# A change to a kernel

A Trainium2 kernel in raw Bass. Each change is traced through the code before it is run; then its result is given, and at the end why.

## The inputs

From the reference program:

~~~python
kernel_name = 'mk_adj_resnorm_d2_adj_r2_7dd7e8'
~~~

The reference program's inputs, by name, type and shape:

~~~text
x: float32 [64, 128, 128]
adj: float32 [64, 128, 128]
nodemask: float32 [64, 128]
L0_gnn_W1: float32 [5, 128, 256]
L0_gnn_b1: float32 [5, 256]
L0_gnn_W2: float32 [5, 256, 128]
L0_gnn_b2: float32 [5, 128]
L0_gnn_fusion_w: float32 [5]
L1_gnn_weight: float32 [5, 128, 128]
L1_gnn_w_ih: float32 [384, 128]
L1_gnn_w_hh: float32 [384, 128]
L1_gnn_b_ih: float32 [384]
L1_gnn_b_hh: float32 [384]
~~~

## The kernel

This version passes the check below. Parts that the changes do not touch are left out, as marked.

~~~python
import concourse.bass as bass
from concourse import mybir
from contextlib import ExitStack
B, N, D = 64, 128, 128
GROUPS = [list(range(25)), [0, 1, 2, 3, 4, 5, 6, 7, 8], [0, 9, 10, 11, 12, 13, 14],
          [6, 7, 8, 12, 13, 14], [3, 4, 5, 9, 10, 11]]
NG = len(GROUPS)
FN = 25
NP = 32
PACK = 128 // NP
HID = 256
HC = HID // 128
LAYERS = 5
GATES = 3 * D
EPS = 1e-5
CB = 16
CHUNKS = B // CB
SB = 4
SLOTS = CB // SB
# ... lines 20 to 22 left out
TILES = [(0, 4, b) for b in range(0, CB, 4)] + [(1, 8, 0), (1, 8, 8)] + [(g, 16, 0) for g in (2, 3, 4)]
NT = len(TILES)
ROWS = [len(GROUPS[g]) * k for g, k, _ in TILES]
TA = [t for t in range(NT) if TILES[t][0] == 0]
TB = [t for t in range(NT) if TILES[t][0] != 0]
OFF = {}
for half in (TA, TB):
    at = 0
    for t in half:
        OFF[t] = at
        at += ROWS[t]
COLS_A, COLS_B = sum(ROWS[t] for t in TA), sum(ROWS[t] for t in TB)
def runs(nodes):
    out = []
    for i, v in enumerate(nodes):
        if out and v == out[-1][1] + out[-1][2]:
            out[-1][2] += 1
        else:
            out.append([i, v, 1])
    return [tuple(r) for r in out]
# ... lines 43 to 53 left out
        self.enter = coming if layer_of(k + 2) == 0 and coming < B // SB else None
        self.feed = self.out == "step" or self.enter is not None
        self.left = visit_of(k - 2) if self.out == "leave" else None
        self.turned = None if self.out != "step" else (k - 2) // PER * (PER - SLOTS) + (k - 2) % PER
class Plan:
    ADJ, Y, HA, HB, SA, SB, OA, OB, GATHER, BACK, REST = 2, 3, 4, 5, 6, 7, 7, 8, 9, 10, (12, 13)
# ... lines 60 to 65 left out
HALVES = (range(SB // 2), range(SB // 2, SB))
EVERY = range(SB)
# ... lines 68 to 71 left out
    return None if c is None or w.i not in Plan.STATS1 else c * SLOTS + Plan.STATS1[w.i]
# ... lines 73 to 80 left out
def build(nc, x, adj, nodemask, W1, b1, W2, b2, fusion_w, weight, w_ih, w_hh, b_ih, b_hh, out):
    f32, f32r = mybir.dt.float32, mybir.dt.float32r
    ALU, ACT, AX = mybir.AluOpType, mybir.ActivationFunctionType, mybir.AxisListType
    ctx = ExitStack()
    with ctx:
        ctx.enter_context(nc.allow_non_contiguous_dma(reason="small rows of the adjacency"))
        def sb(name, shape, dt=f32):
            return ctx.enter_context(nc.sbuf_tensor(name, shape, dt))
        def sem(name):
            return ctx.enter_context(nc.semaphore(name))
        xn = sb("xn", [128, B, D])
        an = sb("an", [128, B, N])
# ... lines 93 to 103 left out
        wh = sb("wh", [128, 2, GATES], f32r)
        wf = sb("wf", [128, LAYERS, 2, GATES], f32r)
        ident = sb("ident", [128, 128])
        w1 = sb("w1", [128, NG, HID])
        w2 = sb("w2", [128, NG, HC, D])
        rows = sb("rows", [NG * HC + NG + 6, 128])
        biasc = sb("biasc", [128, NG * HC + NG + 6])
        maskr = sb("maskr", [B, N])
        maskc = sb("maskc", [128, B])
# ... lines 113 to 118 stand in the diff
        member = sb("member", [128, NT, FN])
        unit = sb("unit", [128, NT, FN])
# ... lines 121 to 134 left out
        ha = sb("ha", [128, HC, COLS_A])
        hb = sb("hb", [128, HC, COLS_B])
        fused = sb("fused", [128, CB * NP])
        part = sb("part", [128, COLS_B])
        wir = rg[:, 0, 0:GATES].rearrange("p (c d) -> p c d", c=3)
        whr = rg[:, 1, 0:GATES].rearrange("p (c d) -> p c d", c=3)
        wl = zg[:].rearrange("p o (l d) -> p (o l) d", d=D)[:, 0:LAYERS, :]
        wlt = cg[:].rearrange("p o (l d) -> p (o l) d", d=D)[:, 0:LAYERS, :]
        wit = ng[:, 0, 0:GATES]
        st1, ag1 = sb("st1", [128, SLOTS, SB, 6]), sb("ag1", [128, SLOTS, SB, 2])
        rs1, nm1 = sb("rs1", [128, SLOTS, SB]), sb("nm1", [128, SLOTS, SB])
        st2, ag2 = sb("st2", [128, SLOTS, SB, 6]), sb("ag2", [128, SLOTS, SB, 2])
# ... lines 147 to 155 stand in the diff
        def b1c(g, c):
# ... lines 157 to 168 stand in the diff
        prep_c, deg_ok, pow_ok, am_ok, bda_ok, bdb_ok = map(sem, ("prep_c", "deg_ok", "pow_ok", "am_ok", "bda_ok", "bdb_ok"))
        t_ps, y_ps, h_ps, s_ps, o_ps, f_ps = map(sem, ("t_ps", "y_ps", "h_ps", "s_ps", "o_ps", "f_ps"))
        na_ok, nb_ok, ya_ok, yb_ok, ha_ok, hb0_ok, hb1_ok, sa_ok, sb_ok, oa_ok, ob_ok, x_ok, a_ok = map(sem, (
            "na_ok", "nb_ok", "ya_ok", "yb_ok", "ha_ok", "hb0_ok", "hb1_ok", "sa_ok", "sb_ok", "oa_ok", "ob_ok", "x_ok", "a_ok"))
        r_ps, i_ps, z_ps, T_ps, X_ps, F_ps, G_ps = map(sem, ("r_ps", "i_ps", "z_ps", "T_ps", "X_ps", "F_ps", "G_ps"))
        r_ok, z_ok, n_ok, t1_ok, c_ok, d_ok, e_ok, h_ok = map(sem, ("r_ok", "z_ok", "n_ok", "t1_ok", "c_ok", "d_ok", "e_ok", "h_ok"))
        hi_ok, lo_ok, nat_ok, ghi_ok, glo_ok = map(sem, ("hi_ok", "lo_ok", "nat_ok", "ghi_ok", "glo_ok"))
        bn1, ln1_st, ln1_rs, ln1_ok, sum_ok, bn2, ln2_st, ln2_rs, ln2_ok, out_ok = map(sem, (
            "bn1", "ln1_st", "ln1_rs", "ln1_ok", "sum_ok", "bn2", "ln2_st", "ln2_rs", "ln2_ok", "out_ok"))
        gathered, dev1, dev2, ln1_dve, ln1_pool, hT_ok = map(sem, (
            "gathered", "dev1", "dev2", "ln1_dve", "ln1_pool", "hT_ok"))
        block = ctx.enter_context(nc.Block())
        def tile_rows(dram, c, t):
            g, k, b0 = TILES[t]
            for i, v, n in runs(GROUPS[g]):
                yield i * k, n * k, dram[c * CB + b0:c * CB + b0 + k, v:v + n, :].rearrange("k n d -> n k d")
        def load_adj_rows(eng, c, tiles, done):
            for t in tiles:
                for r0, n, src in tile_rows(adj, c, t):
                    eng.dma_start(ac[r0:r0 + n, c, t, :], src[:, :, 0:FN]).then_inc(done, 16)
        def load_x_rows(eng, c, tiles, done):
# ... lines 190 to 224 stand in the diff
            def leave(visit):
                sp.wait_ge(ln2_ok, visit + 1)
                b = visit * SB
                sp.dma_start(out[b:b + SB, :, :].rearrange("b n d -> n b d"), xn[:, b:b + SB, :]).then_inc(out_ok, 16)
            for c in range(2, CHUNKS):
                sp.wait_ge(y_ps, 2 * c)
# ... lines 231 to 237 left out
        def counter(eng, signal):
            n = [0]
            def link(ins):
                n[0] += 1
                ins.then_inc(signal, 1)
                eng.wait_ge(signal, n[0])
            return link
        @block.gpsimd
        def _(pool):
            link = counter(pool, pool_c)
            nc.gpsimd.memset(ac[:, 0], 0.0).then_inc(ac_zero, 1)
            link(nc.gpsimd.memset(ident[:], 0.0))
# ... lines 250 to 260 stand in the diff
            def spread(c):
                pool.wait_ge(am_ok, c + 1)
# ... lines 263 to 269 left out
                for t0, nt, pieces in ((4, 2, [(0, 0, 1, 9)]), (6, 1, [(0, 0, 1, 1), (1, 9, 1, 6)]),
# ... lines 271 to 273 left out
                    for i, v, s, n in pieces:
                        src = a_t[:, :, v:v + n] if s == 1 else a_t[:, 0, v:v + 12].rearrange("p (s m) -> p s m", s=2)[:, :, 0:n]
                        a = nt * s
                        d = bdb[0:r, o + i * k:o + i * k + a * n * k].rearrange("p (a m k) -> p a m k", a=a, k=k)
                        last = nc.gpsimd.tensor_tensor(
                            d, src.unsqueeze(3).to_broadcast([r, a, n, k]),
# ... lines 280 to 304 stand in the diff
            def deviation(ag, rs, nm, done, visit):
                nc.gpsimd.tensor_scalar(rs, ag[:, :, 1], EPS, 1.0, ALU.add, ALU.mult).then_inc(done, 1)
                nc.gpsimd.tensor_scalar(nm, ag[:, :, 0], -1.0, 0.0, ALU.mult, ALU.add).then_inc(done, 1)
                pool.wait_ge(done, 3 * visit + 1)
                nc.gpsimd.tensor_tensor(rs, rs, minus_half[:, 0:SB], ALU.pow).then_inc(done, 1)
                pool.wait_ge(done, 3 * visit + 3)
                return nc.gpsimd.tensor_tensor(nm, nm, rs, ALU.mult)
            def deviation1(visit):
                pool.wait_ge(ln1_st, visit + 1)
                o = visit % SLOTS
                deviation(ag1[:, o], rs1[:, o], nm1[:, o], dev1, visit).then_inc(ln1_rs, 1)
            def deviation2(visit):
                pool.wait_ge(ln2_st, visit + 1)
                o = visit % SLOTS
# ... lines 319 to 343 stand in the diff
                    deviation2(stats2(w))
                if c is not None and w.i in Plan.ONES:
# ... lines 346 to 349 left out
                    spread(w.sg + 2)
            for visit in range((CHUNKS - 1) * SLOTS, B // SB):
# ... lines 352 to 368 stand in the diff
            def adjacency(c):
                act.wait_ge(t_ps, 2 * c + 1)
# ... lines 371 to 375 left out
            def neighbours(c):
                act.wait_ge(y_ps, 2 * c + 1)
                nc.scalar.copy(ya[:], banks(c)["y"][0][:, 0:COLS_A]).then_inc(ya_ok, 1)
            def hidden_a(c):
                for h in range(HC):
                    act.wait_ge(h_ps, 4 * c + 1 + h)
                    nc.scalar.activation(ha[:, h, :], banks(c)["ha"][h][:, 0:COLS_A], ACT.Relu, bias=b1c(0, h)).then_inc(ha_ok, 1)
# ... lines 383 to 397 left out
            def output_b(c):
                act.wait_ge(o_ps, 2 * c + 2)
                for g in range(1, NG):
                    a, b = group_cols(g)
                    nc.scalar.activation(part[:, a:b], banks(c)["o"][1][:, a:b], ACT.Relu, bias=fb2[:, g:g + 1],
                                         scale=fw[:, g:g + 1]).then_inc(ob_ok, 1)
            def norm1(visit, some=EVERY):
                o = visit % SLOTS
                if 0 in some:
                    act.wait_ge(ln1_rs, visit + 1)
# ... lines 408 to 414 stand in the diff
                if 0 in some:
                    act.wait_ge(ln2_rs, visit + 1)
                for q in some:
                    yq = xn[:, visit * SB + q, :]
# ... lines 419 to 448 stand in the diff
            def state(visit, bank):
                if visit < SLOTS:
                    act.wait_ge(lo_ok, visit + 1)
                else:
                    act.wait_ge(X_ps, visit + 1)
                nc.scalar.copy(hT[:, visit % SLOTS, :], bank[:]).then_inc(hT_ok, 1)
            def aggregated(m, bank):
                act.wait_ge(G_ps, m + 1)
                nc.scalar.copy(ghi[:, m % SLOTS, :], bank[:]).then_inc(ghi_ok, 1)
# ... lines 458 to 465 stand in the diff
                c = next_chunk(w)
                if c is not None:
# ... lines 468 to 479 left out
                    if w.i == Plan.OB:
                        output_b(c)
# ... lines 482 to 487 stand in the diff
                    norm1(visit, some)
                for visit, some in apply2(w):
                    norm2(visit, some)
                if w.enter is not None and k >= 2:
                    state(w.enter, PL)
# ... lines 493 to 510 stand in the diff
            for visit in range((CHUNKS - 1) * SLOTS, B // SB):
                norm2(visit)
        @block.vector
# ... lines 514 to 519 stand in the diff
            for t, (g, k, _) in enumerate(TILES):
                for i, v, n in runs(GROUPS[g]):
# ... lines 522 to 527 left out
            def degrees(c):
# ... lines 529 to 531 left out
                if c == 0:
                    dve.wait_ge(ac_in[c], 16 * n_runs(SP_ADJ))
# ... lines 534 to 541 stand in the diff
                TT(flat, ac[:, c].rearrange("p t m -> p (t m)"), member[:].rearrange("p t m -> p (t m)"),
                   ALU.mult).then_inc(prep_c, 1)
                dve.wait_ge(prep_c, 6 * c + 1)
                TT(flat, flat, unit[:].rearrange("p t m -> p (t m)"), ALU.add).then_inc(prep_c, 1)
                dve.wait_ge(prep_c, 6 * c + 2)
                nc.vector.reduce_sum(deg[:], am[:], AX.X).then_inc(prep_c, 1)
                dve.wait_ge(prep_c, 6 * c + 3)
                TS(zero[:], deg[:], 0.0, None, ALU.is_equal).then_inc(prep_c, 1)
# ... lines 550 to 552 left out
            def scaled(c):
                dve.wait_ge(pow_ok, c + 1)
                dve.wait_ge(prep_c, 6 * c + 5)
                TT(dinv[:, c, :], dinv[:, c, :], zero[:], ALU.mult).then_inc(prep_c, 1)
                dve.wait_ge(prep_c, 6 * c + 6)
                some = am[:, len(TA) if c == 0 else 0:NT, :]
                factors = dinv[:, c, len(TA) if c == 0 else 0:NT]
                TT(some, some, factors.unsqueeze(2).to_broadcast(some.shape), ALU.mult).then_inc(am_ok, 1)
                if c == 0:
                    for t in TA:
                        k, r, o = TILES[t][1], ROWS[t], OFF[t]
                        last = STT(bda[0:r, o:o + r].rearrange("p (m k) -> p m k", k=k),
                                   am[0:r, t, :].unsqueeze(2).to_broadcast([r, FN, k]), dinv[0:r, c, t:t + 1],
                                   ksel[k][0:r, :].unsqueeze(1).to_broadcast([r, FN, k]), ALU.mult, ALU.mult)
                    last.then_inc(bda_ok, 1)
# ... lines 568 to 573 left out
            def neighbours(c):
                dve.wait_ge(y_ps, 2 * c + 2)
                nc.vector.tensor_copy(yb[:], banks(c)["y"][1][:, 0:COLS_B]).then_inc(yb_ok, 1)
            def hidden_b0(c):
                dve.wait_ge(h_ps, 4 * c + 3)
                for g in range(1, NG):
                    a, b = group_cols(g)
                    last = TS(hb[:, 0, a:b], banks(c)["hb"][0][:, a:b], b1c(g, 0), 0.0, ALU.add, ALU.max)
                last.then_inc(hb0_ok, 1)
# ... lines 583 to 585 left out
            def second_b2(c):
                dve.wait_ge(s_ps, 3 * c + 3)
                bank = banks(c)["s"][2]
# ... lines 589 to 608 stand in the diff
                    rows_q = banks(c)["f"][q * NP:q * NP + FN, :].rearrange("p (t d) -> p t d", d=D)
# ... lines 610 to 616 stand in the diff
                dve.wait_ge(bn1, visit + 1)
                for q in EVERY:
# ... lines 619 to 625 stand in the diff
                dve.wait_ge(ln1_rs, visit + 1)
                for q in some:
# ... lines 628 to 630 left out
            def lo_state(m, source=None):
                dve.wait_ge(hi_ok, m + 1)
                TT(hlo[:, m % SLOTS, :], hT[:, m % SLOTS, :] if source is None else source[:], hhi[:, m % SLOTS, :],
                   ALU.subtract).then_inc(lo_ok, 1)
            def lo_neighbours(m, bank):
                dve.wait_ge(ghi_ok, m + 1)
                TT(glo[:, m % SLOTS, :], bank[:], ghi[:, m % SLOTS, :], ALU.subtract).then_inc(glo_ok, 1)
# ... lines 638 to 649 left out
            def norm2(visit):
# ... lines 651 to 655 left out
                dve.wait_ge(bn2, visit + 1)
                for q in EVERY:
# ... lines 658 to 695 stand in the diff
                c = next_chunk(w)
                if c is not None:
# ... lines 698 to 716 left out
                    norm2(stats2(w))
                if w.sg + 2 < CHUNKS and w.i == Plan.DEGREES:
# ... lines 719 to 724 stand in the diff
                dve.wait_ge(t1_ok, k + 1)
                TT(cg[:, p, :], cg[:, p, :], PI[:], ALU.add).then_inc(c_ok, 1)
# ... lines 727 to 736 stand in the diff
            final = B // SB - 1
# ... lines 738 to 745 left out
        def _(pe):
            MM, TR = nc.tensor.matmul, nc.tensor.transpose
            pe.wait_ge(ident_ok, 1)
            def fused_weights(l):
                MM(P[WF_BANKS[l]][:, 0:GATES], wlt[:, l, :], wit, start=True, stop=True).then_inc(prep_f, 1)
            def adjacency(c):
                for half, bd, bank, ready in ((TA, bda, banks(c)["adj"][0], bda_ok), (TB, bdb, banks(c)["adj"][1], bdb_ok)):
                    pe.wait_ge(ready, c + 1)
                    for t in half:
                        r, o = ROWS[t], OFF[t]
# ... lines 756 to 765 stand in the diff
                    last.then_inc(y_ps, 1)
            def hidden_a(c):
                pe.wait_ge(ya_ok, c + 1)
                if c:
                    pe.wait_ge(yb_ok, c + 1)
                for h in range(HC):
                    MM(banks(c)["ha"][h][:, 0:COLS_A], w1[:, 0, h * 128:(h + 1) * 128], ya[:], start=True, stop=True).then_inc(h_ps, 1)
# ... lines 773 to 815 left out
            def back(c):
                pe.wait_ge(gathered, ADDS * (c + 1))
                for t in range(CB // PACK):
                    last = TR(banks(c)["f"][:, t * D:(t + 1) * D], fused[:, t * 128:(t + 1) * 128], ident[:])
                last.then_inc(f_ps, 1)
# ... lines 821 to 862 stand in the diff
                return last
            def aggregate(m, bank, src):
                b = visit_of(m) * SB
                for q in range(SB):
                    last = MM(bank[:, q * N:(q + 1) * N], src(q), an[:, b + q, :], start=True, stop=True)
                last.then_inc(G_ps, 1)
            def product(bank, w, g, xhi, xlo, start, stop):
                cols = slice(g * D, (g + 1) * D)
                MM(bank[:], w[:, 0, cols], xhi, start=start, stop=False)
                MM(bank[:], w[:, 0, cols], xlo, start=False, stop=False)
                return MM(bank[:], w[:, 1, cols], xhi, start=False, stop=stop)
# ... lines 874 to 891 stand in the diff
                pe.wait_ge(hi_ok, k + 1)
                pe.wait_ge(lo_ok, k + 1)
# ... lines 894 to 897 left out
                    pe.wait_ge(t1_ok, k)
# ... lines 899 to 904 stand in the diff
                    if w.i == Plan.ADJ:
                        if c == 1:
                            pe.wait_ge(lo_ok, SLOTS)
# ... lines 908 to 914 stand in the diff
                    if w.i == Plan.HA:
                        hidden_a(c)
# ... lines 917 to 926 left out
                        output_b(c)
# ... lines 928 to 935 stand in the diff
                        pe.wait_ge(sum_ok, visit_of(k - 3) + 1)
                    turn(PT, lambda q: hT[:, w.old, q * 128:(q + 1) * 128]).then_inc(T_ps if w.out == "step" else F_ps, 1)
                if w.enter is not None and k >= 2:
                    pe.wait_ge(ob_ok, (NG - 1) * (w.enter // SLOTS + 1))
                    pe.wait_ge(hi_ok, k + 2)
                    pe.wait_ge(hT_ok, w.enter)
                    enter(w.enter, PL)
                pe.wait_ge(ghi_ok, k + 1)
                pe.wait_ge(glo_ok, k + 1)
                xhi, xlo = ghi[:, s, :], glo[:, s, :]
                wl_now = wf[:, w.l]
                product(PR, wl_now, 0, xhi, xlo, False, True).then_inc(r_ps, 1)
                if k:
                    pe.wait_ge(c_ok, k)
# ... lines 950 to 965 stand in the diff
                        aggregate(k + 2, PG, lambda q: nat[:, w.old, q, :])
            for k, bank in ((WINDOWS - 2, PT), (WINDOWS - 1, PL)):
# ... lines 968 to 988 left out
~~~

## The check

Each version is built for the chip and then run in the instruction-level simulator with its race detector on. The run must end, and the outputs must be finite and agree with the reference within bounds. A version can fail by a data race, a semaphore race, a deadlock, NaN or inf, wrong values, a read of memory that it has not written, or a refusal by the build. The simulator fills memory that was never written with NaN and refuses most reads of bytes that still belong to an earlier tile.

## Change 1, to the kernel above

~~~diff
--- before.py
+++ after.py
@@ -113,6 +113,8 @@
         gb = sb("gb", [128, 2])
         fw = sb("fw", [128, NG])
         fmx = sb("fmx", [128, 1])
+        spare = sb("spare", [128, 1])
+        euler = sb("euler", [128, NG])
         fsum = sb("fsum", [128, 1])
         fb2 = sb("fb2", [128, NG])
         ac = sb("ac", [128, CHUNKS, NT, FN])
@@ -147,9 +149,10 @@
         rs2, nm2 = sb("rs2", [128, SLOTS, SB]), sb("nm2", [128, SLOTS, SB])
         P = [ctx.enter_context(nc.psum_tensor(f"p{i}", [128, 512], f32)) for i in range(8)]
         PR, PH, PZ, PI, PT, PG, PL, PM = P
-        WF_BANKS = (1, 0, 5, 7, 2)
-        ALONE = dict(adj=(P[4], P[5]), y=(P[6], P[7]), ha=(P[0], P[3]), hb=(P[4], P[5]), s=(P[6], P[7], P[0]),
-                     o=(P[3], P[4]), f=P[3])
+        WF_BANKS = (3, 4, 5, 6, 7)
+        ALONE = dict(adj=(P[0], P[2]), y=(P[4], P[5]), ha=(P[0], P[2]), hb=(P[1], P[3]), s=(P[6], P[7], P[4]),
+                     o=(P[5], P[0]))
+        BACK0 = (P[3], P[4], P[7], P[2])
         SHARED = dict(adj=(PL, PM), y=(PL, PM), ha=(PL, PM), hb=(PL, PM), s=(PL, PM, PL), o=(PM, PL), f=PM)
         def banks(c):
             return SHARED if c else ALONE
@@ -157,12 +160,14 @@
             return biasc[:, g * HC + c:g * HC + c + 1]
         BI = NG * HC + NG
         bin_, bhn = biasc[:, BI + 2:BI + 3], biasc[:, BI + 5:BI + 6]
-        gates_in, fw_in, w_in, mask_in, wl_in, w1_in, w2_in, xt_in, xt_pool_in, xa_in = map(sem, (
-            "gates_in", "fw_in", "w_in", "mask_in", "wl_in", "w1_in", "w2_in", "xt_in", "xt_pool_in", "xa_in"))
+        wir_in, whr_in, fw_in, w_in, mask_in, wl_in, w1_in, w2_in, xt_in, xta_in, xt_pool_in, xa_in = map(sem, (
+            "wir_in", "whr_in", "fw_in", "w_in", "mask_in", "wl_in", "w1_in", "w2_in", "xt_in", "xta_in", "xt_pool_in", "xa_in"))
+        x0_in, a0_in = [sem(f"x0_in{h}") for h in range(2)], [sem(f"a0_in{h}") for h in range(2)]
         ac_in = [sem(f"ac{c}_in") for c in range(CHUNKS)]
         ac_act_in = sem("ac_act_in")
         ac_pool_in = [sem(f"ac{c}_pool_in") for c in range(2)]
-        wit_ok, wlt_ok = sem("wit_ok"), sem("wlt_ok")
+        wit_ok, wlt_ok, table_ok, sub_ok, f0_ps, x0_ok, a0_ok = map(sem, (
+            "wit_ok", "wlt_ok", "table_ok", "sub_ok", "f0_ps", "x0_ok", "a0_ok"))
         ident_ok, ac_zero, dve_c, pool_c, exp_ok = map(sem, ("ident_ok", "ac_zero", "dve_c", "pool_c", "exp_ok"))
         prep_t, prep_a, prep_f, prep_hi, prep_lo, fw_ok, b_ok = map(sem, (
             "prep_t", "prep_a", "prep_f", "prep_hi", "prep_lo", "fw_ok", "b_ok"))
@@ -190,35 +195,51 @@
             for t in tiles:
                 for r0, n, src in tile_rows(x, c, t):
                     eng.dma_start(xt[r0:r0 + n, t, :], src).then_inc(done, 16)
+        def load_half(eng, dst, src, b, done):
+            eng.dma_start(dst[:, b:b + CB // 2, :], src[b:b + CB // 2, :, :].rearrange("b n d -> n b d")).then_inc(done, 16)
         def load_chunk(eng, c):
             for dst, src in ((xn, x), (an, adj)):
                 for b in (c * CB, c * CB + CB // 2):
-                    eng.dma_start(dst[:, b:b + CB // 2, :], src[b:b + CB // 2, :, :].rearrange("b n d -> n b d")).then_inc(xa_in, 16)
+                    load_half(eng, dst, src, b, xa_in)
         def group_cols(g):
             mine = [t for t in TB if TILES[t][0] == g]
             return OFF[mine[0]], OFF[mine[-1]] + ROWS[mine[-1]]
         def n_runs(tiles):
             return sum(len(runs(GROUPS[TILES[t][0]])) for t in tiles)
-        ADDS = n_runs(TB)
-        SP_ADJ, ACT_ADJ, POOL_ADJ = TB[0:2] + TB[3:4] + TA[0:1], TB[2:3] + TB[4:5] + TA[1:2], TA[2:4]
-        XT_SP, XT_POOL = range(0, NT - 2), range(NT - 2, NT)
-        def gather_part(t, i, v, n):
-            g, k, b0 = TILES[t]
-            into = fused[:].rearrange("p (b n) -> p b n", n=NP)[:, b0:b0 + k, v:v + n]
-            return into, part[:, OFF[t] + i * k:OFF[t] + (i + n) * k].rearrange("p (n k) -> p k n", k=k)
+        SP_ADJ, ACT_ADJ, POOL_ADJ = TB[0:2] + TB[3:4] + TA[0:1], TB[2:3] + TA[1:2], TB[4:5] + TA[2:4]
+        SP_ADJ1, POOL_ADJ1 = TA, TB
+        XT_SP, XT_POOL = TB[0:3], TB[3:5]
+        def gather_parts():
+            rows_ = fused[:].rearrange("p (b n) -> p b n", n=NP)
+            def cols(g):
+                a, b = group_cols(g)
+                return part[:, a:b]
+            yield 1, 0, (rows_[:, :, 0:9].rearrange("p (t k) n -> p t k n", t=2),
+                         cols(1).rearrange("p (t n k) -> p t k n", t=2, n=9))
+            yield 2, 0, (rows_[:, :, 9:15], cols(2)[:, CB:].rearrange("p (n k) -> p k n", k=CB))
+            yield 2, 1, (rows_[:, :, 0:1], cols(2)[:, 0:CB].rearrange("p (n k) -> p k n", k=CB))
+            for g in (3, 4):
+                v = GROUPS[g][0]
+                yield g, 2, (rows_[:, :, v:v + 12].rearrange("p k (s n) -> p s n k", s=2)[:, :, 0:3, :],
+                             cols(g).rearrange("p (s n k) -> p s n k", s=2, n=3))
+        ADDS = 5
         @block.sync
         def _(sp):
             sp.wait_ge(ac_zero, 1)
             load_adj_rows(sp, 0, SP_ADJ, ac_in[0])
+            load_x_rows(sp, 0, TA, xta_in)
             load_x_rows(sp, 0, XT_SP, xt_in)
             sp.dma_start(w2[:], W2.rearrange("g (c h) d -> h g c d", c=HC)).then_inc(w2_in, 16)
             sp.wait_ge(ac_zero, 2)
-            load_adj_rows(sp, 1, TB, ac_in[1])
-            load_chunk(sp, 0)
+            load_adj_rows(sp, 1, SP_ADJ1, ac_in[1])
+            for h in range(2):
+                load_half(sp, xn, x, h * CB // 2, x0_in[h])
+                load_half(sp, an, adj, h * CB // 2, a0_in[h])
             sp.wait_ge(y_ps, 2)
             load_x_rows(sp, 1, range(NT), xt_in)
             for c in range(1, CHUNKS):
-                sp.wait_ge(xa_in, 64 * c)
+                if c >= 2:
+                    sp.wait_ge(xa_in, 64 * (c - 1))
                 load_chunk(sp, c)
                 if c >= 2:
                     load_adj_rows(sp, c, range(NT), ac_in[c])
@@ -250,11 +271,10 @@
             nc.gpsimd.affine_select(out=ident[:], in_=ident[:], compare_op=ALU.not_equal, fill=1.0, base=0,
                                     pattern=[[-1, 128]], channel_multiplier=1).then_inc(ident_ok, 1)
             load_adj_rows(pool, 0, POOL_ADJ, ac_pool_in[0])
-            nc.gpsimd.memset(ac[:, 1:], 0.0).then_inc(ac_zero, 1)
-            nc.gpsimd.memset(fused[:], 0.0)
+            nc.gpsimd.memset(euler[:], 2.718281828459045)
             link(nc.gpsimd.memset(minus_half[:], -0.5))
+            pool.dma_start(fw[:], fusion_w.partition_broadcast(128)).then_inc(fw_in, 16)
             load_x_rows(pool, 0, XT_POOL, xt_pool_in)
-            pool.dma_start(maskr[:], nodemask).then_inc(mask_in, 16)
             def power(c):
                 pool.wait_ge(deg_ok, c + 1)
                 nc.gpsimd.tensor_tensor(dinv[:, c, :], deg[:], minus_half[:], ALU.pow).then_inc(pow_ok, 1)
@@ -280,25 +300,23 @@
                             ksel[k][0:r, :].unsqueeze(1).unsqueeze(1).to_broadcast([r, a, n, k]), ALU.mult)
                 last.then_inc(bdb_ok, 1)
             def ones(visit):
-                pool.wait_ge(xa_in, 64 * (visit // SLOTS) + 64)
+                if visit < SLOTS:
+                    pool.wait_ge(a0_in[visit // 2], 16)
+                else:
+                    pool.wait_ge(xa_in, 64 * (visit // SLOTS))
                 ab = an[:, visit * SB:(visit + 1) * SB, :]
                 nc.gpsimd.tensor_scalar(ab, ab, 0.0, 0.0, ALU.is_equal, ALU.is_equal).then_inc(a_ok, 1)
             def gather(c):
-                n_add = 0
                 pool.wait_ge(oa_ok, c + 1)
-                for t in TB:
-                    g, k, b0 = TILES[t]
+                for g, done, (into, these) in gather_parts():
                     pool.wait_ge(ob_ok, (NG - 1) * c + g)
-                    for i, v, n in runs(GROUPS[g]):
-                        if n_add:
-                            pool.wait_ge(gathered, ADDS * c + n_add)
-                        n_add += 1
-                        into, these = gather_part(t, i, v, n)
-                        nc.gpsimd.tensor_tensor(into, into, these, ALU.add).then_inc(gathered, 1)
+                    if done:
+                        pool.wait_ge(gathered, ADDS * c + done)
+                    nc.gpsimd.tensor_tensor(into, into, these, ALU.add).then_inc(gathered, 1)
             def norm1(visit):
                 o = visit % SLOTS
                 pool.wait_ge(ln1_rs, visit + 1)
-                for q in EVERY:
+                for q in HALVES[1]:
                     xq = xn[:, visit * SB + q, :]
                     last = nc.gpsimd.tensor_scalar(xq, xq, rs1[:, o, q:q + 1], nm1[:, o, q:q + 1], ALU.mult, ALU.add)
                 last.then_inc(ln1_pool, 1)
@@ -319,25 +337,29 @@
                 deviation(ag2[:, o], rs2[:, o], nm2[:, o], dev2, visit).then_inc(ln2_rs, 1)
             power(0)
             spread(0)
-            pool.wait_ge(ac_zero, 2)
-            load_adj_rows(pool, 1, TA, ac_pool_in[1])
-            ones(0)
+            nc.gpsimd.memset(ac[:, 1:], 0.0).then_inc(ac_zero, 1)
+            link(nc.gpsimd.memset(fused[:], 0.0))
+            load_adj_rows(pool, 1, POOL_ADJ1, ac_pool_in[1])
+            pool.dma_start(maskr[:], nodemask).then_inc(mask_in, 16)
+            pool.wait_ge(sub_ok, 1)
+            nc.gpsimd.tensor_tensor(fw[:], euler[:], fw[:], ALU.pow).then_inc(exp_ok, 1)
             power(1)
-            ones(1)
+            ones(2)
             deviation1(0)
-            ones(2)
-            ones(3)
             deviation1(1)
-            for visit in (2, 3):
-                deviation1(visit)
-                norm1(visit)
             spread(1)
+            deviation1(2)
+            norm1(2)
             for w in ALL_WINDOWS:
                 c = next_chunk(w)
                 if c is not None and w.i == Plan.GATHER:
                     gather(c)
                 pool.wait_ge(n_ok, w.k + 1)
                 nc.gpsimd.tensor_tensor(dg[:, w.k % 2, :], hT[:, w.slot, :], ng[:, w.k % 2, :], ALU.subtract).then_inc(d_ok, 1)
+                if w.k == 0:
+                    ones(3)
+                    deviation1(3)
+                    norm1(3)
                 if stats1(w) is not None:
                     deviation1(stats1(w))
                 if stats2(w) is not None:
@@ -352,17 +374,13 @@
                 deviation2(visit)
         @block.scalar
         def _(act):
+            act.dma_start(wir, w_ih.rearrange("(c e) d -> e c d", c=3)).then_inc(wir_in, 16)
+            act.dma_start(wl, weight.rearrange("l c e -> c l e")).then_inc(wl_in, 16)
+            act.dma_start(whr, w_hh.rearrange("(c e) d -> e c d", c=3)).then_inc(whr_in, 16)
             act.wait_ge(ac_zero, 1)
             load_adj_rows(act, 0, ACT_ADJ, ac_act_in)
-            act.dma_start(fw[:], fusion_w.partition_broadcast(128)).then_inc(fw_in, 16)
-            for r0, src in ((0, b1.rearrange("g (c h) -> (g c) h", c=HC)), (NG * HC, b2),
-                            (NG * HC + NG, b_ih.rearrange("(c h) -> c h", h=128)),
-                            (NG * HC + NG + 3, b_hh.rearrange("(c h) -> c h", h=128))):
+            def load_rows(r0, src):
                 act.dma_start(rows[r0:r0 + src.shape[0], :], src).then_inc(w_in, 16)
-            act.dma_start(wir, w_ih.rearrange("(c e) d -> e c d", c=3)).then_inc(gates_in, 16)
-            act.dma_start(whr, w_hh.rearrange("(c e) d -> e c d", c=3)).then_inc(gates_in, 16)
-            act.dma_start(w1[:], W1.rearrange("g d h -> d g h")).then_inc(w1_in, 16)
-            act.dma_start(wl, weight.rearrange("l c e -> c l e")).then_inc(wl_in, 16)
             def high_weights(l):
                 act.wait_ge(prep_f, l + 1)
                 nc.scalar.copy(wf[:, l, 0, :], P[WF_BANKS[l]][:, 0:GATES]).then_inc(prep_hi, 1)
@@ -408,7 +426,7 @@
                 for q in some:
                     xq = xn[:, visit * SB + q, :]
                     last = nc.scalar.activation(xq, xq, ACT.Identity, bias=nm1[:, o, q:q + 1], scale=rs1[:, o, q:q + 1])
-                if SB - 1 in some or visit == 0:
+                if SB - 1 in some or visit < SLOTS:
                     last.then_inc(ln1_ok, 1)
             def norm2(visit, some=EVERY):
                 o = visit % SLOTS
@@ -419,30 +437,38 @@
                     last = nc.scalar.activation(yq, yq, ACT.Identity, bias=nm2[:, o, q:q + 1], scale=rs2[:, o, q:q + 1])
                 if SB - 1 in some:
                     last.then_inc(ln2_ok, 1)
-            act.wait_ge(fw_ok, 1)
-            nc.scalar.activation(fw[:], fw[:], ACT.Exp, bias=fmx[:], accum_out=fsum[:]).then_inc(exp_ok, 1)
-            nc.scalar.activation(fmx[:], fmx[:], ACT.Sigmoid)
+            act.wait_ge(table_ok, 1)
+            nc.scalar.activation(spare[:], spare[:], ACT.Sigmoid)
+            act.wait_ge(prep_t, 1)
+            nc.scalar.copy(wit, P[0][:, 0:GATES]).then_inc(wit_ok, 1)
+            act.wait_ge(prep_t, 2)
+            nc.scalar.copy(wlt[:, 0:4, :], P[2][:].rearrange("p (l d) -> p l d", l=4))
+            nc.scalar.copy(wlt[:, 4, :], P[1][:, GATES:512]).then_inc(wlt_ok, 1)
+            act.dma_start(w1[:], W1.rearrange("g d h -> d g h")).then_inc(w1_in, 16)
+            high_weights(0)
+            load_rows(0, b1.rearrange("g (c h) -> (g c) h", c=HC))
+            load_rows(NG * HC, b2)
+            high_weights(1)
+            load_rows(NG * HC + NG, b_ih.rearrange("(c h) -> c h", h=128))
+            load_rows(NG * HC + NG + 3, b_hh.rearrange("(c h) -> c h", h=128))
+            high_weights(2)
             adjacency(0)
-            act.wait_ge(prep_t, 1)
-            nc.scalar.copy(biasc[:], P[3][:, 128:128 + NG * HC + NG + 6])
-            nc.scalar.copy(maskc[:], P[3][:, 256:256 + B]).then_inc(prep_a, 1)
-            neighbours(0)
-            act.wait_ge(prep_t, 2)
-            nc.scalar.copy(wit, P[0][:, 0:GATES]).then_inc(wit_ok, 1)
+            act.wait_ge(prep_t, 4)
+            nc.scalar.copy(biasc[:], P[3][:, 128:128 + NG * HC + NG + 6]).then_inc(prep_a, 1)
             act.wait_ge(prep_t, 3)
             nc.scalar.copy(wh[:, 0, :], P[1][:, 0:GATES]).then_inc(prep_hi, 1)
+            neighbours(0)
+            high_weights(3)
             act.wait_ge(prep_a, 1)
             hidden_a(0)
-            act.wait_ge(prep_t, 4)
-            nc.scalar.copy(wlt[:, 0:4, :], P[2][:].rearrange("p (l d) -> p l d", l=4))
-            nc.scalar.copy(wlt[:, 4, :], P[1][:, GATES:512]).then_inc(wlt_ok, 1)
+            high_weights(4)
             hidden_b1(0)
             second_a(0)
             act.wait_ge(b_ok, 1)
             output_a(0)
             output_b(0)
-            for l in range(LAYERS):
-                high_weights(l)
+            act.wait_ge(prep_t, 5)
+            nc.scalar.copy(maskc[:], P[1][:, 0:B]).then_inc(prep_a, 1)
             def high_state(visit, bank):
                 act.wait_ge(X_ps, visit + 1)
                 nc.scalar.copy(hhi[:, visit % SLOTS, :], bank[:]).then_inc(hi_ok, 1)
@@ -458,8 +484,8 @@
             norm1(0, HALVES[0])
             high_state(0, PL)
             aggregated(0, PG)
+            norm1(1)
             state(0, PL)
-            norm1(1)
             high_state(1, PM)
             for w in ALL_WINDOWS:
                 k, s, p = w.k, w.slot, w.k % 2
@@ -482,6 +508,8 @@
                 if w.out == "step":
                     act.wait_ge(T_ps, w.turned + 1)
                     nc.scalar.copy(nat[:, w.old], PT[:].rearrange("p (b d) -> p b d", b=SB)).then_inc(nat_ok, 1)
+                if k == 1:
+                    high_state(2, PL)
                 act.wait_ge(r_ps, k + 1)
                 nc.scalar.activation(rg[:, p, :], PR[:], ACT.Sigmoid, bias=gb[:, 0:1]).then_inc(r_ok, 1)
                 for visit, some in apply1(w):
@@ -493,18 +521,23 @@
                     high_state(w.enter, PL)
                 if k == 0:
                     state(1, PM)
+                    norm1(2, HALVES[0])
+                if k == 1:
+                    state(2, PL)
+                    norm1(3, HALVES[0])
                 act.wait_ge(z_ps, k + 1)
                 nc.scalar.activation(zg[:, p, :], PZ[:], ACT.Sigmoid, bias=gb[:, 1:2]).then_inc(z_ok, 1)
                 act.wait_ge(c_ok, k + 1)
                 nc.scalar.activation(ng[:, p, :], cg[:, p, :], ACT.Tanh, bias=bin_).then_inc(n_ok, 1)
                 if k == 0:
                     aggregated(1, PT)
-                if k < 2:
-                    high_state(w.enter, PL)
-                if w.feed:
+                if k == 1:
+                    aggregated(2, PG)
+                    high_state(3, PL)
+                    aggregated(3, PG)
+                    state(3, PL)
+                if w.feed and k >= 2:
                     aggregated(k + 2, PG)
-                if k < 2:
-                    state(w.enter, PL)
                 if w.turn == "step":
                     act.wait_ge(h_ok, k)
                     nc.scalar.copy(hhi[:, w.prev, :], hT[:, w.prev, :]).then_inc(hi_ok, 1)
@@ -514,6 +547,7 @@
         def _(dve):
             link = counter(dve, dve_c)
             TT, TS, STT = nc.vector.tensor_tensor, nc.vector.tensor_scalar, nc.vector.scalar_tensor_tensor
+            nc.vector.memset(spare[:], 0.0).then_inc(table_ok, 1)
             link(nc.vector.memset(member[:], 0.0))
             link(nc.vector.memset(unit[:], 0.0))
             dve.wait_ge(ident_ok, 1)
@@ -534,8 +568,8 @@
                     dve.wait_ge(ac_act_in, 16 * n_runs(ACT_ADJ))
                     dve.wait_ge(ac_pool_in[c], 16 * n_runs(POOL_ADJ))
                 elif c == 1:
-                    dve.wait_ge(ac_in[c], 16 * n_runs(TB))
-                    dve.wait_ge(ac_pool_in[c], 16 * n_runs(TA))
+                    dve.wait_ge(ac_in[c], 16 * n_runs(SP_ADJ1))
+                    dve.wait_ge(ac_pool_in[c], 16 * n_runs(POOL_ADJ1))
                 else:
                     dve.wait_ge(ac_in[c], 16 * n_runs(range(NT)))
                 flat = am[:].rearrange("p t m -> p (t m)")
@@ -589,20 +623,24 @@
                 nc.vector.tensor_copy(s2[0:ROWS[6], 6, :], bank[0:ROWS[6], 0:128])
                 nc.vector.tensor_copy(s2[0:ROWS[7], 7:9, :], bank[0:ROWS[7], 128:384].rearrange("p (t d) -> p t d", t=2)).then_inc(sb_ok, 1)
             def gather(c):
-                n_add = 0
                 dve.wait_ge(oa_ok, c + 1)
-                for t in TB:
-                    g, k, b0 = TILES[t]
+                for g, done, (into, these) in gather_parts():
                     dve.wait_ge(ob_ok, (NG - 1) * c + g)
-                    for i, v, n in runs(GROUPS[g]):
-                        if n_add:
-                            dve.wait_ge(gathered, ADDS * c + n_add)
-                        n_add += 1
-                        into, these = gather_part(t, i, v, n)
-                        TT(into, into, these, ALU.add).then_inc(gathered, 1)
+                    if done:
+                        dve.wait_ge(gathered, ADDS * c + done)
+                    TT(into, into, these, ALU.add).then_inc(gathered, 1)
+            def add_visit(visit):
+                dve.wait_ge(x0_in[visit // 2], 16)
+                dve.wait_ge(f0_ps, visit + 1)
+                xv = xn[0:FN, visit * SB:(visit + 1) * SB, :].rearrange("p b d -> p (b d)")
+                TT(xv, xv, BACK0[visit][0:FN, :], ALU.add).then_inc(x0_ok, 1)
+            def ones(visit):
+                dve.wait_ge(a0_in[visit // 2], 16)
+                ab = an[:, visit * SB:(visit + 1) * SB, :]
+                TS(ab, ab, 0.0, 0.0, ALU.is_equal, ALU.is_equal).then_inc(a0_ok, 1)
             def add(c, first, some=range(PACK)):
-                dve.wait_ge(xa_in, 64 * c + 64)
-                dve.wait_ge(f_ps, c + 1)
+                dve.wait_ge(xa_in, 64 * c)
+                dve.wait_ge(f_ps, c)
                 lo, hi = (0, 1) if first else (1, CB // PACK)
                 xc = xn[0:FN, c * CB:(c + 1) * CB, :].rearrange("p (t k) d -> p t k d", k=PACK)
                 for q in some:
@@ -610,7 +648,10 @@
                     TT(xc[:, lo:hi, q, :], xc[:, lo:hi, q, :], rows_q[:, lo:hi, :], ALU.add).then_inc(x_ok, 1)
             def norm1(visit):
                 o = visit % SLOTS
-                dve.wait_ge(x_ok, 2 * PACK * (visit // SLOTS) + (PACK if visit % SLOTS == 0 else 2 * PACK))
+                if visit < SLOTS:
+                    dve.wait_ge(x0_ok, visit + 1)
+                else:
+                    dve.wait_ge(x_ok, 2 * PACK * (visit // SLOTS - 1) + (PACK if visit % SLOTS == 0 else 2 * PACK))
                 for q in EVERY:
                     last = nc.vector.bn_stats(st1[:, o, q, :], xn[:, visit * SB + q, :])
                 last.then_inc(bn1, 1)
@@ -619,7 +660,7 @@
                     last = nc.vector.bn_aggr(ag1[:, o, q, :], st1[:, o, q, :])
                 last.then_inc(ln1_st, 1)
             def low_weights(l):
-                dve.wait_ge(prep_hi, l + 2)
+                dve.wait_ge(prep_hi, l + 1 if l < 3 else l + 2)
                 TT(wf[:, l, 1, :], P[WF_BANKS[l]][:, 0:GATES], wf[:, l, 0, :], ALU.subtract).then_inc(prep_lo, 1)
             def half_norm1(visit, some):
                 o = visit % SLOTS
@@ -658,38 +699,43 @@
                     last = nc.vector.bn_aggr(ag2[:, o, q, :], st2[:, o, q, :])
                 last.then_inc(ln2_st, 1)
             degrees(0)
-            dve.wait_ge(fw_in, 16)
-            nc.vector.tensor_reduce(fmx[:], fw[:], AX.X, ALU.max, negate=True).then_inc(fw_ok, 1)
+            for l in range(3):
+                low_weights(l)
             scaled(0)
             adjacency(0)
+            dve.wait_ge(prep_hi, 4)
+            TT(wh[:, 1, :], P[1][:, 0:GATES], wh[:, 0, :], ALU.subtract).then_inc(prep_lo, 1)
+            neighbours(0)
+            low_weights(3)
+            dve.wait_ge(fw_in, 16)
+            link(nc.vector.tensor_reduce(fmx[:], fw[:], AX.X, ALU.max, negate=True))
+            TS(fw[:], fw[:], fmx[:], None, ALU.add).then_inc(sub_ok, 1)
+            low_weights(4)
+            hidden_b0(0)
             dve.wait_ge(exp_ok, 1)
+            link(nc.vector.reduce_sum(fsum[:], fw[:], AX.X))
             link(nc.vector.reciprocal(fsum[:], fsum[:]))
             link(TS(fw[:], fw[:], fsum[:], None, ALU.mult))
             dve.wait_ge(prep_a, 1)
             TT(gb[:], biasc[:, BI:BI + 2], biasc[:, BI + 3:BI + 5], ALU.add)
             TT(fb2[:], biasc[:, NG * HC:BI], fw[:], ALU.mult).then_inc(b_ok, 1)
-            neighbours(0)
-            dve.wait_ge(prep_hi, 1)
-            TT(wh[:, 1, :], P[1][:, 0:GATES], wh[:, 0, :], ALU.subtract).then_inc(prep_lo, 1)
-            hidden_b0(0)
             second_b1(0)
             second_b2(0)
             degrees(1)
             gather(0)
-            add(0, True)
+            ones(0)
+            add_visit(0)
             norm1(0)
-            for l in (2, 1, 0, 4):
-                low_weights(l)
+            add_visit(1)
+            norm1(1)
             half_norm1(0, HALVES[1])
-            add(0, False, range(2))
+            add_visit(2)
+            ones(1)
             lo_state(0, PL)
-            add(0, False, range(2, PACK))
+            add_visit(3)
+            scaled(1)
             lo_neighbours(0, PG)
-            norm1(1)
-            low_weights(3)
             norm1(2)
-            norm1(3)
-            scaled(1)
             lo_state(1, PM)
             for w in ALL_WINDOWS:
                 k, s, p = w.k, w.slot, w.k % 2
@@ -719,6 +765,8 @@
                     degrees(w.sg + 2)
                 if k and ALL_WINDOWS[k - 1].turn == "step":
                     lo_state(k + 2)
+                if k == 1:
+                    lo_state(2, PL)
                 dve.wait_ge(r_ok, k + 1)
                 STT(cg[:, p, :], PH[:], bhn, rg[:, p, :], ALU.add, ALU.mult).then_inc(t1_ok, 1)
                 dve.wait_ge(i_ps, k + 1)
@@ -727,10 +775,15 @@
                 if w.turn:
                     end_step(k, w.prev)
                 if k == 0:
+                    norm1(3)
                     lo_neighbours(1, PT)
-                if w.enter is not None:
-                    lo_state(k + 2, PL if k < 2 else None)
-                if w.feed:
+                if k == 1:
+                    lo_neighbours(2, PG)
+                    lo_state(3, PL)
+                    lo_neighbours(3, PG)
+                if k >= 2 and w.enter is not None:
+                    lo_state(k + 2)
+                if k >= 2 and w.feed:
                     lo_neighbours(k + 2, PG)
                 if w.sg + 2 < CHUNKS and w.i == Plan.SCALED:
                     scaled(w.sg + 2)
@@ -756,10 +809,14 @@
                         last = TR(bank[0:r, o:o + r], bd[0:r, o:o + r], ident[0:r, 0:r])
                     last.then_inc(t_ps, 1)
             def neighbours(c):
-                pe.wait_ge(xt_in, 16 * (n_runs(XT_SP) + n_runs(range(NT)) * c))
-                pe.wait_ge(xt_pool_in, 16 * n_runs(XT_POOL))
+                pe.wait_ge(xta_in, 16 * n_runs(TA))
+                if c:
+                    pe.wait_ge(xt_in, 16 * (n_runs(XT_SP) + n_runs(range(NT)) * c))
                 for half, nn, bank, ready in ((TA, na, banks(c)["y"][0], na_ok), (TB, nb, banks(c)["y"][1], nb_ok)):
                     pe.wait_ge(ready, c + 1)
+                    if c == 0 and half is TB:
+                        pe.wait_ge(xt_in, 16 * n_runs(XT_SP))
+                        pe.wait_ge(xt_pool_in, 16 * n_runs(XT_POOL))
                     for t in half:
                         r, o = ROWS[t], OFF[t]
                         last = MM(bank[:, o:o + r], xt[0:r, t, :], nn[0:r, o:o + r], start=True, stop=True)
@@ -821,42 +878,54 @@
             def stay_warm(n, bank):
                 for _ in range(n):
                     TR(bank[:, 0:128], ident[:], ident[:])
-            stay_warm(78, PM)
+            def back_visit(visit):
+                for q in range(SB):
+                    b = visit * SB + q
+                    last = TR(BACK0[visit][0:FN, q * D:(q + 1) * D], fused[:, b * NP:b * NP + FN], ident[:])
+                last.then_inc(f0_ps, 1)
+            stay_warm(20, PM)
+            pe.wait_ge(wir_in, 16)
+            for i in range(3):
+                last = TR(P[0][:, i * 128:(i + 1) * 128], wir[:, i, :], ident[:])
+            last.then_inc(prep_t, 1)
+            pe.wait_ge(wl_in, 16)
+            for l in range(4):
+                TR(P[2][:, l * 128:(l + 1) * 128], wl[:, l, :], ident[:])
+            TR(P[1][:, GATES:512], wl[:, 4, :], ident[:]).then_inc(prep_t, 1)
+            pe.wait_ge(whr_in, 16)
+            for i in range(3):
+                last = TR(P[1][:, i * 128:(i + 1) * 128], whr[:, i, :], ident[:])
+            last.then_inc(prep_t, 1)
+            pe.wait_ge(wit_ok, 1)
+            pe.wait_ge(wlt_ok, 1)
+            for l in range(LAYERS):
+                fused_weights(l)
+            stay_warm(10, P[0])
             adjacency(0)
             nr = NG * HC + NG + 6
             pe.wait_ge(w_in, 16 * 4)
-            TR(P[3][:, 128:128 + nr], rows[:], ident[0:nr, 0:nr])
-            pe.wait_ge(mask_in, 16)
-            TR(P[3][:, 256:256 + B], maskr[:], ident[0:B, 0:B]).then_inc(prep_t, 1)
-            pe.wait_ge(gates_in, 32)
-            for i in range(3):
-                last = TR(P[0][:, i * 128:(i + 1) * 128], wir[:, i, :], ident[:])
-            last.then_inc(prep_t, 1)
-            for i in range(3):
-                last = TR(P[1][:, i * 128:(i + 1) * 128], whr[:, i, :], ident[:])
-            last.then_inc(prep_t, 1)
+            pe.wait_ge(prep_lo, 3)
+            TR(P[3][:, 128:128 + nr], rows[:], ident[0:nr, 0:nr]).then_inc(prep_t, 1)
             neighbours(0)
             pe.wait_ge(w1_in, 16)
-            pe.wait_ge(wit_ok, 1)
+            hidden_a(0)
             pe.wait_ge(prep_a, 1)
-            hidden_a(0)
+            pe.wait_ge(prep_lo, 4)
             hidden_b(0)
-            pe.wait_ge(wl_in, 16)
-            pe.wait_ge(prep_lo, 1)
-            for l in range(4):
-                last = TR(P[2][:, l * 128:(l + 1) * 128], wl[:, l, :], ident[:])
-            TR(P[1][:, GATES:512], wl[:, 4, :], ident[:]).then_inc(prep_t, 1)
             pe.wait_ge(w2_in, 16)
+            pe.wait_ge(prep_lo, 6)
             second_a(0)
             second_b1(0)
             second_b2(0)
             output_a(0)
             output_b(0)
-            pe.wait_ge(wlt_ok, 1)
-            for l in range(LAYERS):
-                fused_weights(l)
-            back(0)
-            stay_warm(36, PT)
+            pe.wait_ge(mask_in, 16)
+            TR(P[1][:, 0:B], maskr[:], ident[0:B, 0:B]).then_inc(prep_t, 1)
+            stay_warm(16, PM)
+            pe.wait_ge(gathered, ADDS)
+            for visit in range(SLOTS):
+                back_visit(visit)
+            stay_warm(26, PR)
             def turn(bank, src):
                 for q in range(SB):
                     last = TR(bank[:, q * 128:(q + 1) * 128], src(q), ident[:])
@@ -874,18 +943,16 @@
             def entering(visit):
                 return lambda q: xn[:, visit * SB + q, :]
             def enter(visit, bank):
-                if visit < 2 or visit >= SLOTS:
-                    pe.wait_ge(ln1_ok, visit + 1 if visit < 2 else visit - 1)
-                else:
+                pe.wait_ge(ln1_ok, visit + 1)
+                if visit in (2, 3):
                     pe.wait_ge(ln1_pool, visit - 1)
                 if visit == 0:
                     pe.wait_ge(ln1_dve, 1)
                 turn(bank, entering(visit)).then_inc(X_ps, 1)
             enter(0, PL)
-            pe.wait_ge(a_ok, 1)
-            pe.wait_ge(prep_lo, 2)
+            pe.wait_ge(a0_ok, 1)
             aggregate(0, PG, entering(0))
-            pe.wait_ge(prep_lo, 5)
+            pe.wait_ge(prep_a, 2)
             for w in ALL_WINDOWS:
                 k, s = w.k, w.slot
                 xhi, xlo = hhi[:, s, :], hlo[:, s, :]
@@ -899,6 +966,8 @@
                 product(PH, wh, 2, xhi, xlo, True, True)
                 if k:
                     pe.wait_ge(z_ok, k)
+                if k == 0:
+                    pe.wait_ge(x0_ok, SLOTS)
                 product(PZ, wh, 1, xhi, xlo, True, False)
                 c = next_chunk(w)
                 if c is not None:
@@ -908,7 +977,7 @@
                         pe.wait_ge(hi_ok, k + 2)
                         pe.wait_ge(hT_ok, SLOTS * c)
                         if c > 1:
-                            pe.wait_ge(x_ok, 2 * PACK * c)
+                            pe.wait_ge(x_ok, 2 * PACK * (c - 1))
                         adjacency(c)
                     if w.i == Plan.Y:
                         neighbours(c)
@@ -928,8 +997,10 @@
                     if w.i == Plan.BACK:
                         back(c)
                 if k == 0:
-                    pe.wait_ge(prep_lo, 6)
                     enter(1, PM)
+                if k == 1:
+                    pe.wait_ge(hT_ok, 1)
+                    enter(2, PL)
                 if w.out:
                     pe.wait_ge(h_ok, k - 1)
                     if k >= 3 and layer_of(k - 3) == LAYERS - 1:
@@ -950,16 +1021,21 @@
                 product(PI, wl_now, 2, xhi, xlo, True, True).then_inc(i_ps, 1)
                 product(PZ, wl_now, 1, xhi, xlo, False, True).then_inc(z_ps, 1)
                 if k == 0:
+                    pe.wait_ge(a0_ok, 2)
+                    aggregate(1, PT, entering(1))
+                if k == 1:
+                    pe.wait_ge(glo_ok, 1)
+                    pe.wait_ge(a_ok, 1)
+                    aggregate(2, PG, entering(2))
+                    pe.wait_ge(hT_ok, 3)
+                    enter(3, PL)
+                    pe.wait_ge(glo_ok, 3)
                     pe.wait_ge(a_ok, 2)
-                    aggregate(1, PT, entering(1))
-                if k < 2:
-                    pe.wait_ge(lo_ok, 2 * k + 1)
-                    pe.wait_ge(hT_ok, 2 * k + 1)
-                    enter(w.enter, PL)
-                if w.feed:
-                    pe.wait_ge(glo_ok, k + 2 if k else 1)
+                    aggregate(3, PG, entering(3))
+                if w.feed and k >= 2:
+                    pe.wait_ge(glo_ok, k + 2)
                     if w.enter is not None:
-                        pe.wait_ge(a_ok, w.enter + 1)
+                        pe.wait_ge(a_ok, w.enter - 1)
                         aggregate(k + 2, PG, entering(w.enter))
                     else:
                         pe.wait_ge(nat_ok, w.turned + 1)
~~~

### Trace

1. The hunks, in order:
   - New `spare` and `euler`, a new `WF_BANKS` and `ALONE` map, and `BACK0`.
   - Split DMA semaphores (`wir_in`, `whr_in`, `xta_in`, `x0_in`, `a0_in`).
   - New loads on SP. `gather_parts` with `ADDS = 5` replaces the per-run adds.
   - Pool: late memsets of `ac[:, 1:]` and `fused`, softmax by `pow`, `ones`/`deviation1` moved.
   - ACT: weight loads first, table warm-up, new preparation order.
   - DVE: `add_visit`, `ones`, new `low_weights` order.
   - PE: weight transposes first, `back_visit`, new entry of visits 2 and 3.

2. Do the tile splits cover everything? TB is tiles 4 to 8. SP has TB[0:2], TB[3] and TA[0]; ACT has TB[2] and TA[1]; Pool has TB[4] and TA[2:4]. That is all nine, and `degrees(0)` waits on the same lists. For chunk 0, `xt` is TA on `xta_in`, TB[0:3] on `xt_in` and TB[3:5] on `xt_pool_in`. `neighbours(0)` waits for each before the half that uses it.

3. Is `gather_parts` the same sum? Group 1 adds to nodes 0..8 and group 2 to 9..14, which are disjoint. Node 0 then waits `gathered` 1, the first add. Groups 3 (6-8, 12-14) and 4 (3-5, 9-11) wait for 2, so both earlier writers are done. With v=6 the slice 6:18 split in two rows of six, first three kept, gives 6-8 and 12-14. The operands have three free dimensions at most. The counts total five, equal to `ADDS`.

4. Can the late `fused` memset overwrite `output_a(0)`? It is linked on Pool before `wait_ge(sub_ok, 1)` and the `pow` that raises `exp_ok`. DVE waits `exp_ok` before `b_ok`, and ACT waits `b_ok` before `output_a(0)`. Ordered. The Pool loads of `ac[:, 1]` also follow that link, and each Q7 core takes its instructions in order, so the memset of `ac` is finished by then.

5. Softmax: `fw_in` precedes the max, the max is linked, the shifted `fw` raises `sub_ok`, Pool computes `euler` to that power in SBUF, and DVE sums it after `exp_ok`. `euler` is written before the linked `minus_half` memset.

6. `prep_hi` on ACT rises for l=0,1,2, then `wh` (4), then l=3 (5), l=4 (6). `low_weights` waits l+1 below 3 and l+2 after, which matches. `prep_lo` is 1,2,3, `wh` 4, then 5 and 6. PE waits 3 before rows go to P3 and y to P4/P5, 4 before hb in P1/P3, and 6 before s in P6/P7. Those reuses are covered.

7. Now P1 at the start, which holds two things. PE runs
   `TR(P[1][:, GATES:512], wl[:, 4, :], ident[:]).then_inc(prep_t, 1)` (value 2), then `pe.wait_ge(whr_in, 16)`, then three `TR(P[1][:, i * 128:(i + 1) * 128], whr[:, i, :], ident[:])`.
   ACT waits `prep_t` 2, copies P2 (512 columns) and then runs `nc.scalar.copy(wlt[:, 4, :], P[1][:, GATES:512]).then_inc(wlt_ok, 1)`. Does PE wait for that read before writing columns 0:384 of the same bank? `pe.wait_ge(wlt_ok, 1)` stands only after the `whr` transposes.

8. Could `whr_in` supply the order? It is raised by a DMA that ACT issued at its very start, before any copy, so its arrival says nothing about the ACT read. `prep_t` 2 orders only the read after the `wl` transposes. The removed code had `pe.wait_ge(prep_lo, 1)` between the `whr` data in P1 and the `wl` transpose into P1; the reversed order has no counterpart.

9. Is it a conflict with disjoint columns? The columns are 384:512 against 0:384, on all 128 partitions, so every quadrant of P1 is shared. The Trainium skill's PSUM page states that a TensorE write and a ScalarE access to one bank and quadrant at once collide even at disjoint columns. On timing, `whr` is queued directly after `wl`, and ACT first spends about 684 cycles (some 0.57 µs) on the P2 copy. The window therefore admits the overlap.

10. Remaining bank reuse. `back_visit` uses P3, P4, P7 and P2; their earlier readers (`hidden_b1`, `second_b2`, the s copies, `hidden_a`) precede `gathered` 5. PZ is P2, and `pe.wait_ge(x0_ok, SLOTS)` at k=0 covers it, as well as PM, PT and PI after it. PH is P1, and `prep_a` 2 follows the mask read.

11. Entry of visits 0 to 3:
    - `ln1_ok` now rises for each of visits 0..3, and `enter` waits visit+1; Pool's halves give `ln1_pool` 1 and 2.
    - At k=1, `enter(2, PL)` needs `hT_ok` 1, which followed `lo_ok` 1. DVE's `lo_state(2, PL)` precedes `r_ok`, so ACT's `state(2)` gets `lo_ok` 3.
    - PE then issues aggregate 2, `enter(3)` after `hT_ok` 3, and aggregate 3 after `glo_ok` 3.
    - ACT and DVE follow in that same order, so no cycle appears.
    - Pool reaches `deviation1(3)` after `n_ok` 1, and DVE's `norm1(3)` at k=0 feeds it.

12. Masks of `an`: DVE makes visits 0 and 1 (`a0_ok` 1, 2) and Pool 2 and 3 (`a_ok` 1, 2). Visit 4 waits `a_ok` 3, which is right. For chunks from 1, `xa_in` 64c, `f_ps` c and `x_ok` counted from c-1 match, since chunk 0 no longer raises them.

13. Weighing: counts, values and waits elsewhere hold together. The single fault found is P1, written by PE for `whr` while ACT may still read the `wl` block of the same bank, with no wait between. It sits early in the run, before any output. It would stay unseen only if bank sharing at disjoint columns is not counted when unordered, or if the read happens to finish first under a detector that goes by time. The forecast is a PSUM bank conflict.

Verdict before the run: it fails with a data race (chance of passing: 27 in 100).

### Result

The version failed with a data race.

~~~text
PsumBankConflict: PSUM bank conflict (core 0): Activation READ(p1) and the earlier PE WRITE(p1) both use PSUM bank 1, partitions 0-31, and nothing orders them: the earlier instruction is PE instruction #31 and engine Activation is only synchronized with PE instructions through #28.
Prior Instruction I-3733 :  PE Matmult out=[dt.float32@p1_set+256:[[512, 128], [1, 128]]] in=[dt.float32@ident_set:[[128, 128], [1, 128]], dt.float32@rg_set+768:[[1024, 128], [1, 128]]] start_tensor_calc=True stop_tensor_calc=True is_transpose=True tile_size=(128, 128) tile_position=(0, 0)  update:S[prep_t]++1
Current Instruction I-733 : ACT TensorCopy out=[dt.float32@cg_set+512:[[1024, 128], [1, 128]]] in=[dt.float32@p1_set+384:[[512, 128], [1, 128]]]  update:S[wlt_ok]++1
~~~

## Trying a fix

Step 7 of the trace found this. PE instruction #31 is the `wl` transpose with `prep_t`, the last PE write the message names; ACT's copy (columns from 384 of p1, raising `wlt_ok`) still reads the bank. PE must wait for `wlt_ok` before the `whr` transposes write there. But the message puts a further point first: ACT is synchronized only through PE #28.

~~~diff
--- before.py
+++ after.py
@@ -894,4 +894,5 @@
             TR(P[1][:, GATES:512], wl[:, 4, :], ident[:]).then_inc(prep_t, 1)
             pe.wait_ge(whr_in, 16)
+            pe.wait_ge(wlt_ok, 1)
             for i in range(3):
                 last = TR(P[1][:, i * 128:(i + 1) * 128], whr[:, i, :], ident[:])
~~~

`wlt_ok` rises only after ACT's read of `P[1][:, GATES:512]`, so the three `whr` transposes cannot meet it. ACT needs only `prep_t` 1 and 2 to get there, both raised earlier, so no cycle arises, and no count changes. The later wait for `wlt_ok` becomes redundant. The risk is a second fault in the reordered preparation or in the entry of visits 0 to 3, which the first one hid. Chance of passing: 77 in 100.

The patched version passed the check.

The pass confirms that the missing wait was the only fault the check finds; the patched version was not run on a chip. It cures the fault and gives up the overlap of the `whr` transposes with ACT's two `wlt` copies. The try's "PE instruction #31 is the `wl` transpose" is false: `p1_set+256` from `rg_set+768` is the third `whr` transpose, and #28 is the `wl` one. So "a further point" does not exist. The try's "ACT needs only `prep_t` 1 and 2" leaves out ACT's waits for `ac_zero` and `table_ok`; Pool and DVE raise those without waiting for the `whr` transposes, so there is still no cycle.

## Why change 1 failed

20 warm-up, 3 `wir` and 5 `wl` transposes make 28, so ACT is ordered after the `wl` block but not against the three `whr` transposes that follow. The rule is that a PSUM bank is guarded by bank and quadrant, not by address.

Before the change, `pe.wait_ge(prep_lo, 1)` held the `wl` transpose until the `whr` data in P1 had been read, and `pe.wait_ge(wlt_ok, 1)` held the next write to P1. The reversed order kept the second wait but let the `whr` transposes pass in front of it.

The Trainium skill's PSUM page says that a TensorE write against a ScalarE read of one bank and quadrant raises an error, even at disjoint columns, and mostly spoils the read. A chip would be harmed whenever the two overlap (not run).

The trace in hindsight. The forecast was right. Steps 7 to 9 decided it and hold: the missing wait, why `whr_in` cannot stand in for it, and the shared bank. The arithmetic agrees: 172 + 512 = 684 cycles at 1.2 GHz, about 0.57 µs. The result settles step 13's doubt: this checker does count unordered accesses to one bank at disjoint columns. Steps 4 and 10 lean in part on left-out bodies, such as `output_a` and `hidden_b1`; the patched version does not touch those lines, and its pass showed no second fault.

To carry over. When preparation steps that share a PSUM bank and quadrant are reordered, check that each TensorE write is ordered after another engine's earlier reads of that bank and quadrant, even at other columns; the arrival of the write's own input by a DMA issued before those reads does not supply that order.
